# Redistribution of the x1 and x2 row scaling among the Vector, Pool and Scalar engines in the src0 pass, with the matching signals

A Trainium2 kernel in raw Bass, reviewed for correctness before it was run.

## The reference

~~~python
import numpy as np
import jax
import jax.numpy as jnp
def _softmax(x, axis=-1):
    return jax.nn.softmax(x, axis=axis)
def _gelu(x):
    return jax.nn.gelu(x, approximate=True)
def _silu(x):
    return jax.nn.silu(x)
def _sigmoid(x):
    return jax.nn.sigmoid(x)
def _layernorm(x, axis=-1, eps=1e-05):
    m = jnp.mean(x, axis=axis, keepdims=True)
    v = jnp.var(x, axis=axis, keepdims=True)
    return (x - m) / jnp.sqrt(v + eps)
def _scatter_add(tgt, idx, src, axis=0):
    return tgt.at[idx].add(src)
def _segment_sum(src, seg, n):
    return jax.ops.segment_sum(src, seg, n)
kernel_name = 'mk_gnn_resnorm_d4_gnn_r64_7ea0d1'
def setup_inputs(seed: int=0):
    np.random.seed(seed)
    _w = jnp.asarray
    def _rec_inputs():
        import jax
        import jax.numpy as jnp
        _gk = jax.random.key(seed)
        x = -0.000202 + 1 * jax.random.normal(jax.random.fold_in(_gk, 1), (100000, 128), jnp.float32)
        src = jax.random.randint(jax.random.fold_in(_gk, 2), (25000,), 0, 100000, jnp.int32)
        dst = jax.random.randint(jax.random.fold_in(_gk, 3), (25000,), 0, 100000, jnp.int32)
        _o = jnp.argsort(dst, stable=True)
        src = src[_o]
        dst = dst[_o]
        edge_attr3_10x16 = -6.74381e-05 + 0.999835 * jax.random.normal(jax.random.fold_in(_gk, 12), (25000, 10, 16), jnp.float32)
        edge_weight = jax.random.uniform(jax.random.fold_in(_gk, 14), (25000,), jnp.float32, 0.0, 1)
        return (x, src, dst, edge_attr3_10x16, edge_weight)
    x, src, dst, edge_attr3_10x16, edge_weight = _rec_inputs()
    def _L0_gnn_setup():
        import jax, jax.numpy as jnp
        import numpy as np
        LOG2 = 0.6931471805599453
        N_NODES = 50000
        N_EDGES = 500000
        NUM_HEADS = 10
        NUM_FILTERS = 16
        HIDDEN = 128
        key = jax.random.key(seed)
        ks = jax.random.split(key, 6)
        v = jax.random.normal(ks[0], (N_NODES, HIDDEN), dtype=jnp.float32)
        e = jax.random.normal(ks[1], (N_EDGES, NUM_HEADS, NUM_FILTERS), dtype=jnp.float32)
        edge_index = jax.random.randint(ks[2], (2, N_EDGES), 0, N_NODES, dtype=jnp.int64)
        d_in = NUM_HEADS * NUM_FILTERS
        W1 = jax.random.normal(ks[3], (HIDDEN, d_in), dtype=jnp.float32) * (1.0 / np.sqrt(d_in))
        b1 = jnp.zeros((HIDDEN,), dtype=jnp.float32)
        W2 = jax.random.normal(ks[4], (HIDDEN, HIDDEN), dtype=jnp.float32) * (1.0 / np.sqrt(HIDDEN))
        b2 = jnp.zeros((HIDDEN,), dtype=jnp.float32)
        return {'v': v, 'e': e, 'edge_index': edge_index, 'W1': W1, 'b1': b1, 'W2': W2, 'b2': b2}
    _L0_gnn_all = _L0_gnn_setup()
    _L0_gnn_in = {k: v for k, v in _L0_gnn_all.items() if k in ('W1', 'b1', 'W2', 'b2')}
    del _L0_gnn_all
    def _L1_gnn_setup():
        import jax, jax.numpy as jnp
        import numpy as np
        N_NODES = 50000
        N_EDGES = 12500
        D_IN = 128
        D_OUT = 128
        key = jax.random.key(seed)
        k = jax.random.split(key, 6)
        feat = jax.random.normal(k[0], (N_NODES, D_IN), dtype=jnp.float32)
        edge_weight = jax.random.uniform(k[1], (N_EDGES,), dtype=jnp.float32)
        src_idx = jax.random.randint(k[2], (N_EDGES,), 0, N_NODES, dtype=jnp.int32)
        dst_idx = jax.random.randint(k[3], (N_EDGES,), 0, N_NODES, dtype=jnp.int32)
        gain = float(np.sqrt(2.0))
        bound = gain * float(np.sqrt(6.0 / (D_IN + D_OUT)))
        W_self = jax.random.uniform(k[4], (D_OUT, D_IN), dtype=jnp.float32, minval=-bound, maxval=bound)
        W_neigh = jax.random.uniform(k[5], (D_OUT, D_IN), dtype=jnp.float32, minval=-bound, maxval=bound)
        b_self = jnp.zeros((D_OUT,), dtype=jnp.float32)
        b_neigh = jnp.zeros((D_OUT,), dtype=jnp.float32)
        return {'feat': feat, 'edge_weight': edge_weight, 'src_idx': src_idx, 'dst_idx': dst_idx, 'W_self': W_self, 'b_self': b_self, 'W_neigh': W_neigh, 'b_neigh': b_neigh}
    _L1_gnn_all = _L1_gnn_setup()
    _L1_gnn_in = {k: v for k, v in _L1_gnn_all.items() if k in ('W_self', 'b_self', 'W_neigh', 'b_neigh')}
    del _L1_gnn_all
    def _L2_gnn_setup():
        import jax, jax.numpy as jnp
        import numpy as np
        N_NODES = 100000
        N_EDGES = 25000
        F_IN = 128
        F_OUT = 128
        key = jax.random.key(seed)
        k1, k2, k3, k4, k5 = jax.random.split(key, 5)
        features = jax.random.normal(k1, (N_NODES, F_IN), dtype=jnp.float32)
        scale = float(np.sqrt(2.0 / (F_IN + F_OUT)))
        w_s = jax.random.normal(k2, (F_IN, F_OUT), dtype=jnp.float32) * scale
        w_n = jax.random.normal(k3, (F_IN, F_OUT), dtype=jnp.float32) * scale
        src = jax.random.randint(k4, (N_EDGES,), 0, N_NODES, dtype=jnp.int32)
        dst = jax.random.randint(k5, (N_EDGES,), 0, N_NODES, dtype=jnp.int32)
        return {'features': features, 'w_s': w_s, 'w_n': w_n, 'src': src, 'dst': dst}
    _L2_gnn_all = _L2_gnn_setup()
    _L2_gnn_in = {k: v for k, v in _L2_gnn_all.items() if k in ('w_s', 'w_n')}
    del _L2_gnn_all
    def _L3_gnn_setup():
        import jax, jax.numpy as jnp
        import numpy as np
        N_NODES = 30000
        IN_CH = 128
        HID_CH = 256
        K = 3
        N_EDGES = 7500
        def _norm_weights(edge_index, n):
            src, dst = (edge_index[0], edge_index[1])
            mask = src != dst
            ones = jnp.where(mask, 1.0, 0.0)
            deg = jax.ops.segment_sum(ones, src, num_segments=n)
            dis = jnp.where(deg > 0, deg ** (-0.5), 0.0)
            w = jnp.where(mask, -dis[src] * dis[dst], 0.0)
            return (src, dst, w)
        def _cheb_conv(x, src, dst, w, W, b, n):
            def lap(h):
                return jax.ops.segment_sum(w[:, None] * h[src], dst, num_segments=n)
            Tx_prev = x
            out = x @ W[0]
            if W.shape[0] > 1:
                Tx_cur = lap(x)
                out = out + Tx_cur @ W[1]
                for k in range(2, W.shape[0]):
                    Tx_next = 2.0 * lap(Tx_cur) - Tx_prev
                    out = out + Tx_next @ W[k]
                    Tx_prev, Tx_cur = (Tx_cur, Tx_next)
            return out + b
        key = jax.random.key(seed)
        k1, k2, k3, k4, k5, k6 = jax.random.split(key, 6)
        x = jax.random.normal(k1, (N_NODES, IN_CH), dtype=jnp.float32)
        edge_index = jax.random.randint(k2, (2, N_EDGES), 0, N_NODES, dtype=jnp.int64)
        s1 = (1.0 / (IN_CH * K)) ** 0.5
        s2 = (1.0 / (HID_CH * K)) ** 0.5
        W1 = jax.random.uniform(k3, (K, IN_CH, HID_CH), jnp.float32, -s1, s1)
        b1 = jax.random.uniform(k4, (HID_CH,), jnp.float32, -s1, s1)
        W2 = jax.random.uniform(k5, (K, HID_CH, IN_CH), jnp.float32, -s2, s2)
        b2 = jax.random.uniform(k6, (IN_CH,), jnp.float32, -s2, s2)
        return {'x': x, 'edge_index': edge_index, 'W1': W1, 'b1': b1, 'W2': W2, 'b2': b2}
    _L3_gnn_all = _L3_gnn_setup()
    _L3_gnn_in = {k: v for k, v in _L3_gnn_all.items() if k in ('W1', 'b1', 'W2', 'b2')}
    del _L3_gnn_all
    return {'x': x, 'src': src, 'dst': dst, 'edge_attr3_10x16': edge_attr3_10x16, 'edge_weight': edge_weight, 'L0_gnn_W1': _L0_gnn_in['W1'], 'L0_gnn_b1': _L0_gnn_in['b1'], 'L0_gnn_W2': _L0_gnn_in['W2'], 'L0_gnn_b2': _L0_gnn_in['b2'], 'L1_gnn_W_self': _L1_gnn_in['W_self'], 'L1_gnn_b_self': _L1_gnn_in['b_self'], 'L1_gnn_W_neigh': _L1_gnn_in['W_neigh'], 'L1_gnn_b_neigh': _L1_gnn_in['b_neigh'], 'L2_gnn_w_s': _L2_gnn_in['w_s'], 'L2_gnn_w_n': _L2_gnn_in['w_n'], 'L3_gnn_W1': _L3_gnn_in['W1'], 'L3_gnn_b1': _L3_gnn_in['b1'], 'L3_gnn_W2': _L3_gnn_in['W2'], 'L3_gnn_b2': _L3_gnn_in['b2']}
def reference(x, src, dst, edge_attr3_10x16, edge_weight, L0_gnn_W1, L0_gnn_b1, L0_gnn_W2, L0_gnn_b2, L1_gnn_W_self, L1_gnn_b_self, L1_gnn_W_neigh, L1_gnn_b_neigh, L2_gnn_w_s, L2_gnn_w_n, L3_gnn_W1, L3_gnn_b1, L3_gnn_W2, L3_gnn_b2):
    import jax
    import jax.numpy as jnp
    def _L0_gnn_ref(v, e, edge_index, W1, b1, W2, b2):
        import jax, jax.numpy as jnp
        import numpy as np
        LOG2 = 0.6931471805599453
        N_NODES = 50000
        N_EDGES = 500000
        NUM_HEADS = 10
        NUM_FILTERS = 16
        HIDDEN = 128
        i = edge_index[1]
        E = e.shape[0]
        e_flat = e.reshape(E, -1)
        agg = jax.ops.segment_sum(e_flat, i, num_segments=v.shape[0])
        h = agg @ W1.T + b1
        h = jax.nn.softplus(h) - LOG2
        h = h @ W2.T + b2
        return v + h
    def _L1_gnn_ref(feat, edge_weight, src_idx, dst_idx, W_self, b_self, W_neigh, b_neigh):
        import jax, jax.numpy as jnp
        import numpy as np
        N_NODES = 50000
        N_EDGES = 12500
        D_IN = 128
        D_OUT = 128
        msgs = feat[src_idx] * edge_weight[:, None]
        neigh = jax.ops.segment_sum(msgs, dst_idx, num_segments=feat.shape[0])
        ws = jax.ops.segment_sum(edge_weight, dst_idx, num_segments=feat.shape[0])
        h_neigh = neigh / jnp.maximum(ws, 1.0)[:, None]
        rst = (feat @ W_self.T + b_self + h_neigh @ W_neigh.T + b_neigh) / 2.0
        return rst
    def _L2_gnn_ref(features, w_s, w_n, src, dst):
        import jax, jax.numpy as jnp
        import numpy as np
        N_NODES = 100000
        N_EDGES = 25000
        F_IN = 128
        F_OUT = 128
        self_conv = features @ w_s
        nbr_conv = features @ w_n
        messages = nbr_conv[src]
        n = features.shape[0]
        agg = jax.ops.segment_sum(messages, dst, num_segments=n)
        return jax.nn.relu(self_conv + agg)
    def _L3_gnn_ref(x, edge_index, W1, b1, W2, b2):
        import jax, jax.numpy as jnp
        import numpy as np
        N_NODES = 30000
        IN_CH = 128
        HID_CH = 256
        K = 3
        N_EDGES = 7500
        def _norm_weights(edge_index, n):
            src, dst = (edge_index[0], edge_index[1])
            mask = src != dst
            ones = jnp.where(mask, 1.0, 0.0)
            deg = jax.ops.segment_sum(ones, src, num_segments=n)
            dis = jnp.where(deg > 0, deg ** (-0.5), 0.0)
            w = jnp.where(mask, -dis[src] * dis[dst], 0.0)
            return (src, dst, w)
        def _cheb_conv(x, src, dst, w, W, b, n):
            def lap(h):
                return jax.ops.segment_sum(w[:, None] * h[src], dst, num_segments=n)
            Tx_prev = x
            out = x @ W[0]
            if W.shape[0] > 1:
                Tx_cur = lap(x)
                out = out + Tx_cur @ W[1]
                for k in range(2, W.shape[0]):
                    Tx_next = 2.0 * lap(Tx_cur) - Tx_prev
                    out = out + Tx_next @ W[k]
                    Tx_prev, Tx_cur = (Tx_cur, Tx_next)
            return out + b
        n = x.shape[0]
        src, dst, w = _norm_weights(edge_index, n)
        h = jax.nn.relu(_cheb_conv(x, src, dst, w, W1, b1, n))
        return _cheb_conv(h, src, dst, w, W2, b2, n)
    edge_index = jnp.stack([src, dst])
    x = _layernorm(x + _L0_gnn_ref(x, edge_attr3_10x16, edge_index, L0_gnn_W1, L0_gnn_b1, L0_gnn_W2, L0_gnn_b2), axis=-1)
    x = _layernorm(x + _L1_gnn_ref(x, edge_weight, src, dst, L1_gnn_W_self, L1_gnn_b_self, L1_gnn_W_neigh, L1_gnn_b_neigh), axis=-1)
    x = _layernorm(x + _L2_gnn_ref(x, L2_gnn_w_s, L2_gnn_w_n, src, dst), axis=-1)
    x = _layernorm(x + _L3_gnn_ref(x, edge_index, L3_gnn_W1, L3_gnn_b1, L3_gnn_W2, L3_gnn_b2), axis=-1)
    return x
_drawn_inputs = setup_inputs
def setup_inputs(seed=0):
    import zlib
    import numpy as np
    out = dict(_drawn_inputs(seed))
    spreads = {'L0_gnn_b1': (0.0, 0.1),
     'L0_gnn_b2': (0.0, 0.1),
     'L1_gnn_b_self': (0.0, 0.1),
     'L1_gnn_b_neigh': (0.0, 0.1)}
    factors = {'L3_gnn_b1': 6.248}
    for name, (base, spread) in spreads.items():
        noise = np.random.default_rng([zlib.crc32(name.encode()), seed]).standard_normal(out[name].shape)
        drawn = base * np.exp(spread * noise) if base else spread * noise
        out[name] = jnp.asarray(drawn.astype(out[name].dtype))
    for name, factor in factors.items():
        out[name] = (out[name] * factor).astype(out[name].dtype)
    return out
~~~

## The kernel before

This version passed the check below.

Parts that the change does not touch are left out, as marked.

~~~python
from contextlib import ExitStack
import concourse.bass as bass
from concourse import mybir
F32 = mybir.dt.float32
F16 = mybir.dt.float16
I32 = mybir.dt.int32
U8 = mybir.dt.uint8
ALU = mybir.AluOpType
ACT = mybir.ActivationFunctionType
P = 128
NODES = 100000
EDGES = 25000
ATTR = 160
HID = 256
TILES = -(-EDGES // P)
QUADS = TILES // 4
SLOTS = TILES * P
FULL = EDGES // P
REST = EDGES - FULL * P
BLOCKS = -(-NODES // 512)
LAST_BLOCK = NODES - 512
PAD = 1 << 20
BINS = -(-NODES // P)
EPS = 1e-5
RING = 4
assert TILES == 4 * QUADS and QUADS % 2 == 1 and BLOCKS % 2 == 0
class Turn:
    def __init__(self, c):
        self.c, self.b, self.r = c, c & 1, c % RING
    def less(self, k):
        return Turn(self.c - k)
    def lin(self, scale, add=0):
        return scale * self.c + add
    def inside(self, n):
# ... lines 35 to 67 left out
def gnn_kernel(nc, x, src, dst, attr, ew, W1, b1, W2, b2, Wself, bself, Wneigh, bneigh, ws, wn, G1, gb1, G2, gb2, out):
    ctx = ExitStack()
    with ctx:
        def sb(name, shape, dt=F32):
            return ctx.enter_context(nc.sbuf_tensor(name, shape, dt))
        def sem(name):
            return ctx.enter_context(nc.semaphore(name))
        def dram(name, shape):
            return nc.dram_tensor(name, shape, F32).ap()
# ... lines 77 to 127 left out
        ps = ctx.enter_context(nc.psum_tensor("ps", [P, 8, 512], F32))
# ... lines 129 to 132 left out
        SELF, NEIGH = (5, 3), (7, 6)
        HALVES = ((6, 7), (3, 5))
        FIRST = (5, 7)
        def all4(row):
            return row.unsqueeze(1).to_broadcast([P, 4, row.shape[1]])
        turns = {"tgt0": QUADS, "src0": QUADS, "nodes": BLOCKS, "index": 0, "L1": QUADS, "L2": QUADS, "T1": QUADS,
                 "T2": QUADS, "LH": QUADS, "LU": QUADS}
        PASSES = list(turns)
        AGG = ["tgt0", "L1", "L2", "T1", "T2", "LH", "LU"]
        LATE = {"tgt0": 3, "L1": 1, "L2": 1, "T1": 1, "T2": 1, "LH": 1, "LU": 1}
# ... lines 143 to 145 left out
        def transfer(name, at_once=2, **n):
            return Transfer([sem(f"{name}_{j}") for j in range(at_once)], n, turns)
        x_gathered = transfer("x_gathered", tgt0=4, src0=4)
        attr_in = transfer("attr_in", RING, tgt0=1)
        out_scattered = transfer("out_scattered", RING, LU=4)
        x_in = transfer("x_in", nodes=1)
        xe_in = transfer("xe_in", RING, L1=1, L2=1, T1=1, LH=1, LU=1)
        pre_arrived = transfer("pre_arrived", T2=1)
        x3_in = transfer("x3_in", LU=1)
        rows_in = transfer("rows_in", RING, L1=4, L2=4, T1=4, T2=4, LH=4, LU=4)
        tail_in = sem("tail_in")
        dst_arrived = transfer("dst_arrived", tgt0=1)
        look_in = transfer("look_in", nodes=2)
        out_st = transfer("out_st", tgt0=1, src0=1, nodes=1)
        oe_st = transfer("oe_st", RING, L1=1, L2=1, T1=1, T2=1, LH=1)
        more_st = transfer("more_st", src0=1, T1=1, T2=1, LH=1)
        x3_st = transfer("x3_st", src0=1)
        h_st = transfer("h_st", src0=1)
        y0_made = signal("y0_made", "src0 nodes")
        x3_made = signal("x3_made", "src0 nodes")
        x3b_made = signal("x3b_made", "nodes")
        bn0, mv0, rs0, y1_made = (signal(n, "src0 nodes") for n in ("bn0", "mv0", "rs0", "y1_made"))
        u2_made, bn2, mv2, tv2, rs2 = (signal(n, "src0 nodes") for n in ("u2_made", "bn2", "mv2", "tv2", "rs2"))
        y3_made, bn3, mv3, rs3, off3_made, looked_up = (
            signal(n, "nodes") for n in ("y3_made", "bn3", "mv3", "rs3", "off3_made", "looked_up"))
        x1_made, rs1, x2_made, x2_most, h_biased, off2 = (
            signal(n, "src0") for n in ("x1_made", "rs1", "x2_made", "x2_most", "h_biased", "off2"))
        same_made, ew_put, ws_turned, ws_taken, ws_max = (
            signal(n, "tgt0") for n in ("same_made", "ew_put", "ws_turned", "ws_taken", "ws_max"))
        weighed = signal("weighed", "L1 T1 T2 LH LU")
        carried = signal("carried", {p: 2 if p in ("tgt0", "LH") else 1 for p in AGG})
        step = signal("step", {"tgt0": 2, "L1": 2, "L2": 1, "LU": 3})
        off_e = signal("off_e", "tgt0")
        bn_e, mv_e = signal("bn_e", "tgt0 L1 L2 LU"), signal("mv_e", "tgt0 L1 L2 LU")
        rs_e = signal("rs_e", "L1 L2 LU")
        out_made = signal("out_made", "tgt0 nodes L1 L2 LH LU")
        pre_added = signal("pre_added", "T2")
        y0T_kept, sd0, y1T_kept, squared, x3T_kept, sd2 = (
            signal(n, "src0 nodes") for n in ("y0T_kept", "sd0", "y1T_kept", "squared", "x3T_kept", "sd2"))
        sd1, h_kept = signal("sd1", "src0"), signal("h_kept", "src0 T2")
        sd3 = signal("sd3", "nodes")
        hidden = signal("hidden", {"nodes": 2, "T2": 1})
        softplus, ln_e = signal("softplus", {"tgt0": 4}), signal("ln_e", "tgt0")
        sd_e = signal("sd_e", "tgt0 L1 L2 LU")
        turned_kept = signal("turned_kept", "L1 L2 T1")
# ... lines 191 to 193 left out
        y0_turned, p1_made, y1_turned, p2_made, x3_turned, h_made = (
            signal(n, "src0 nodes") for n in ("y0_turned", "p1_made", "y1_turned", "p2_made", "x3_turned", "h_made"))
        p3_made = signal("p3_made", "nodes")
        summed = signal("summed", {p: 1 for p in AGG})
# ... lines 198 to 241 left out
        LOADS, EDGE_LOADS = 15, 12
        COUNTED = [c for c in range(TILES) if c % 3 == 0]
        PUT = [c for c in range(TILES) if c % 3 != 0]
        V_COLS, V_WEIGHTS, V_BTC, V_TABLE = 1, 2, 3, 4
        block = ctx.enter_context(nc.Block())
        @block.sync
        def _(sp):
# ... lines 249 to 285 left out
            def edge_pass(p, state=None, store=None):
# ... lines 287 to 307 left out
                def turn(g):
# ... lines 309 to 321 left out
                    if p == "T1":
                        pre_kept.wait(sp, p, g)
                        sp.dma_start(one(h_pre, g), hb[:, g.b].rearrange("p k d -> p (k d)")).then_inc(more_st.of(g), 16)
                    if p == "T2":
                        h_kept.wait(sp, p, g)
                        sp.dma_start(quad_of(state_h, g), hb[:, g.b]).then_inc(more_st.of(g), 16)
                    if p == "LH":
                        u_kept.wait(sp, p, g)
                        sp.dma_start(quad_of(lap2, g), y1[:, g.b]).then_inc(more_st.of(g), 16)
                enter(sp, p)
                for c in range(3):
# ... lines 333 to 337 left out
                if p in more_st.n:
                    more_st.wait_all(sp, p)
                leave(sp)
            def attr_load(g):
                if not g.inside(QUADS):
                    return
                summed.wait(sp, "tgt0", g, back=RING)
# ... lines 345 to 352 left out
            def dst_load(g):
                if not g.inside(QUADS):
                    return
                same_made.wait(sp, "tgt0", g, back=2)
# ... lines 357 to 359 left out
                    .then_inc(dst_arrived.of(g), 16)
            def tgt0_turn(g):
                attr_load(g.less(-3))
                dst_load(g.less(-2))
                g = g.less(LATE["tgt0"])
                if not g.inside(QUADS):
                    return
                out_made.wait(sp, "tgt0", g)
                sp.dma_start(quad_of(state1, g), outb[:, g.b]).then_inc(out_st.of(g), 16)
            enter(sp, "tgt0")
            dst_load(Turn(0))
            dst_load(Turn(1))
            for c in range(3):
                attr_load(Turn(c))
            run_turns(QUADS, LATE["tgt0"], tgt0_turn)
            out_st.wait_all(sp, "tgt0")
            leave(sp)
            def src0_turn(g):
                for signal_, g_, t, buf, tr in ((x1_made, g, state1, outb, out_st), (x2_made, g.less(1), state2, x3b, more_st),
                                                (x3_made, g.less(2), state3, x3, x3_st), (h_kept, g.less(4), state_h, hb, h_st)):
                    if g_.inside(QUADS):
                        signal_.wait(sp, "src0", g_)
                        if signal_ is x2_made:
                            x2_most.wait(sp, "src0", g_)
                        sp.dma_start(quad_of(t, g_, 1), buf[:, g_.b]).then_inc(tr.of(g_), 16)
            enter(sp, "src0")
            run_turns(QUADS, 4, src0_turn)
            for tr in (out_st, more_st, x3_st, h_st):
                tr.wait_all(sp, "src0")
            leave(sp)
            def x_load(g):
                if g.inside(BLOCKS):
                    y0_made.wait(sp, "nodes", g, back=2)
                    sp.dma_start(xin[:, g.b], block_of(x, g)).then_inc(x_in.of(g), 16)
            def nodes_turn(g):
                x_load(g.less(-2))
                g5 = g.less(5)
                if g5.inside(BLOCKS):
                    out_made.wait(sp, "nodes", g5)
                    if g5.c == BLOCKS - 1:
                        out_st.wait(sp, "nodes", g5, back=1)
                    sp.dma_start(block_of(out, g5), outb[:, g5.b]).then_inc(out_st.of(g5), 16)
            enter(sp, "nodes")
            x_load(Turn(0))
            x_load(Turn(1))
            run_turns(BLOCKS, 5, nodes_turn)
            out_st.wait_all(sp, "nodes")
            leave(sp)
            skip(sp, "index")
            edge_pass("L1", state1, store=state2)
            edge_pass("L2", state2, store=state3)
            edge_pass("T1", state3, store=lap1)
            edge_pass("T2", store=near_out)
# ... lines 413 to 415 left out
        def _(pool):
            gp = nc.gpsimd
            gp.memset(zeros[:, :], 0.0).then_inc(pstep, 1)
            gp.memset(ident[:, :], 0.0)
            gp.memset(W1Tb[:, :], 0.0)
            gp.memset(zero_i[:, :], 0)
            gp.memset(put_back, 0.0)
            gp.memset(ones[:, :], 1.0).then_inc(pstep, 1)
            for n, v in enumerate((EPS / 4, EPS, EPS * EPS, 0.5)):
                gp.memset(consts[:, n:n + 1], v)
# ... lines 426 to 431 left out
            gp.iota(s_i, pattern=[[0, TILES]], base=0, channel_multiplier=1)
            gp.iota(flat(u2)[:, 0:BINS].bitcast(I32), pattern=[[1, BINS]], base=0, channel_multiplier=0).then_inc(pstep, 1)
            pool.wait_ge(pstep, 4)
            gp.drain().then_inc(fixed, 1)
            pool.wait_ge(put_zeroed, 16)
            pool.wait_ge(vstep, V_COLS)
            for c in PUT:
                gp.indirect_dma_start(out=node_put, in_=put_code[:, c:c + 1], in_offset=None, bounds_check=P * BINS - 1,
                                      oob_is_err=False,
                                      out_offset=bass.IndirectOffsetOnAxis(ap=put_row[:, c:c + 1], axis=0))\
                    .then_inc(code_put, 16)
            leave(pool)
            def gather(p, g, table_, index, dest, at, width, arrived, waits):
                for s, back in waits:
                    s.wait(pool, p, g, back=back)
                for k in range(4):
                    c = 4 * g.c + k
                    gp.indirect_dma_start(out=dest[:, at, k, 0:width], out_offset=None, in_=table_,
                                          in_offset=bass.IndirectOffsetOnAxis(ap=index[:, c:c + 1], axis=0))\
                        .then_inc(arrived.of(g), 16)
            enter(pool, "tgt0")
            def put_weights(g):
                if not g.inside(QUADS):
                    return
                summed.wait(pool, "tgt0", g, back=RING)
                gp.tensor_copy(rows[:, g.r, :, ATTR:ATTR + 1], ew_col[:, 4 * g.c:4 * g.c + 4].unsqueeze(2))\
                    .then_inc(ew_put.sem, 1)
            def tgt0_turn(g):
                if g.c == QUADS - 4:
                    last = g.less(-3)
                    summed.wait(pool, "tgt0", last, back=RING)
                    gp.memset(rows[:, last.r, 3, 0:ATTR], 0.0).then_inc(zeroed, 1)
                put_weights(g.less(-3))
                gather("tgt0", g, x, dst_g, xin, g.b, P, x_gathered, [(step, 2)])
            for c in range(3):
                put_weights(Turn(c))
            run_turns(QUADS, 0, tgt0_turn)
            leave(pool)
            def make_y0(p, g):
                (x_in if p == "nodes" else x_gathered).wait(pool, p, g)
                y0_turned.wait(pool, p, g, back=2)
                bn0.wait(pool, p, g, back=2)
                if p == "src0":
                    x1_made.wait(pool, p, g, back=2)
                gp.tensor_tensor(y0[:, g.b], xin[:, g.b], all4(c0h[:, :]), ALU.add).then_inc(y0_made.sem, 1)
            def row_pass(p, n, meanwhile):
                def turn(g):
                    next_, g1, g2, g3 = g.less(-1), g.less(1), g.less(2), g.less(3)
                    if next_.inside(n):
                        make_y0(p, next_)
                    if p == "nodes" and g3.inside(n):
                        x3_made.wait(pool, p, g3)
                        y3_made.wait(pool, p, g3, back=2)
                        gp.tensor_tensor(x3b[:, g3.b], x3[:, g3.b], all4(gb2_row[:, :]), ALU.add).then_inc(x3b_made.sem, 1)
                    meanwhile(g)
                    if p == "src0" and g1.inside(n):
                        rs1.wait(pool, p, g1)
                        more_st.wait(pool, p, g1, back=2)
                        gp.tensor_scalar(x3b[:, g1.b, 3, :], y1[:, g1.b, 3, :], rs[:, 1, g1.b, 3:4], None, ALU.mult)\
                            .then_inc(x2_made.sem, 1)
                    if p == "nodes" and g2.inside(n):
                        x3_turned.wait(pool, p, g2, back=2)
                        x3b_made.wait(pool, p, g2, back=2)
                        rs2.wait(pool, p, g2)
                        for k in range(4):
                            i = gp.tensor_scalar(x3[:, g2.b, k, :], u2[:, g2.b, k, :], negm[:, g2.b, k:k + 1],
                                                 rs[:, 2, g2.b, k:k + 1], ALU.add, ALU.mult)
                        i.then_inc(x3_made.sem, 1)
                return turn
            def src_rows(g):
                g = g.less(-3)
                if g.inside(QUADS):
                    gather("src0", g, x, src_g, xin, g.b, P, x_gathered, [(y0_made, 2)])
            enter(pool, "src0")
            for c in range(2):
                gather("src0", Turn(c), x, src_g, xin, c, P, x_gathered, [])
            make_y0("src0", Turn(0))
            gather("src0", Turn(2), x, src_g, xin, 0, P, x_gathered, [(y0_made, 2)])
            run_turns(QUADS, 4, row_pass("src0", QUADS, src_rows))
            leave(pool)
            def look(g):
                if g.inside(BLOCKS):
                    look_in.wait(pool, "nodes", g, back=2)
                    looked_up.wait(pool, "nodes", g, back=2)
                    for j in range(2):
                        gp.indirect_dma_start(out=lk[:, g.b, 2 * j:2 * j + 2], out_offset=None, in_=node_table,
                                              in_offset=bass.IndirectOffsetOnAxis(ap=look_idx[:, g.c, j:j + 1], axis=0))\
                            .then_inc(look_in.of(g), 16)
# ... lines 520 to 547 left out
            LEAD = 3
# ... lines 549 to 554 left out
        def _(dve):
# ... lines 556 to 653 left out
            leave(dve)
            def dev(n, b, k):
                return rs[:, n, b, k:k + 1]
            def edge_pass(p):
# ... lines 658 to 694 left out
                def norm(g):
                    sd_e.wait(dve, p, g)
                    v.reciprocal(rs[:, 0, g.b, :], sd[:, 0, g.b, :]).then_inc(rs_e.sem, 1)
                    if p == "L1":
                        return
# ... lines 700 to 708 left out
                def turn(g):
# ... lines 710 to 715 left out
                    if p == "tgt0" and g3.inside(QUADS):
                        sd_e.wait(dve, p, g3)
                        v.scalar_tensor_tensor(off3[:, g3.b, :], mv[:, 0, g3.b, :, 0], -1.0, rs[:, 0, g3.b, :],
                                               ALU.mult, ALU.mult).then_inc(off_e.sem, 1)
# ... lines 720 to 736 left out
                def finish(g):
# ... lines 738 to 759 left out
                    elif p == "LU":
# ... lines 761 to 764 left out
                        turned.wait(dve, p, g)
                        stepped(v.tensor_tensor(y1[:, g.b], bank(4), gb_in[:, g.b], ALU.add), g, 3)
                        moments(g)
                    elif p == "LH":
# ... lines 769 to 782 left out
            def aggregate(n, b, s):
                for k in range(4):
                    i = v.bn_aggr(mv[:, n, b, k, :], bn[:, n, k, :])
                i.then_inc(s.sem, 1)
            def row_pass(p, n):
                nodes = p == "nodes"
                def turn(g):
                    g1, g2, g3, g4, g5 = (g.less(k) for k in (1, 2, 3, 4, 5))
                    i0, i1, i2, i3 = (t.inside(n) for t in (g, g1, g2, g3))
                    i4, i5 = (nodes and t.inside(n) for t in (g4, g5))
                    if i0:
                        y0_made.wait(dve, p, g)
                        stats(0, y0[:, g.b], bn0)
                    if i5:
                        sd3.wait(dve, p, g5)
                        out_made.wait(dve, p, g5, back=2)
                        v.reciprocal(rs[:, 3, g5.b, :], sd[:, 3, g5.b, :]).then_inc(rs3.sem, 1)
                    if i0:
                        bn0.wait(dve, p, g)
                        aggregate(0, g.b, mv0)
                    if i5:
                        rs3.wait(dve, p, g5)
                        v.scalar_tensor_tensor(off3[:, g5.b, :], mv[:, 2, g5.b, :, 0], -1.0, rs[:, 3, g5.b, :],
                                               ALU.mult, ALU.mult).then_inc(off3_made.sem, 1)
                    if i2:
                        sd2.wait(dve, p, g2)
                        x3_made.wait(dve, p, g2, back=2)
                        v.reciprocal(rs[:, 2, g2.b, :], sd[:, 2, g2.b, :]).then_inc(rs2.sem, 1)
                    if i2 and not nodes:
                        rs2.wait(dve, p, g2)
                        v.tensor_tensor(off3[:, g2.b, :], negm[:, g2.b, :], rs[:, 2, g2.b, :], ALU.mult).then_inc(off2.sem, 1)
                    if nodes and i1:
                        look_in.wait(dve, p, g1)
                        v.tensor_scalar(looked[:, bass.ds(g1.lin(1), 1), :].rearrange("p a c -> p (a c)"), lk[:, g1.b, :],
                                        1.0, None, ALU.mult).then_inc(looked_up.sem, 1)
                    if i0:
                        sd0.wait(dve, p, g)
                        v.reciprocal(rs[:, 0, g.b, :], sd[:, 0, g.b, :]).then_inc(rs0.sem, 1)
                        rs0.wait(dve, p, g)
                        p1_made.wait(dve, p, g)
                        y1_turned.wait(dve, p, g, back=2)
                        squared.wait(dve, p, g, back=2)
                        if not nodes:
                            x2_made.wait(dve, p, g, back=2)
                        for k in range(4):
                            i = v.scalar_tensor_tensor(y1[:, g.b, k, :], bank(3)[:, k, :], dev(0, g.b, k), b1c[:, :],
                                                       ALU.mult, ALU.add)
                        i.then_inc(y1_made.sem, 1)
                        if not nodes:
                            out_st.wait(dve, p, g, back=2)
                            for k in range(4):
                                i = v.tensor_scalar(outb[:, g.b, k, :], y0[:, g.b, k, :], mv[:, 0, g.b, k, 0:1],
                                                    dev(0, g.b, k), ALU.subtract, ALU.mult)
                            i.then_inc(x1_made.sem, 1)
                    if i1:
                        p2_made.wait(dve, p, g1)
                        y1_made.wait(dve, p, g1)
                        x3_made.wait(dve, p, g1, back=2)
                        v.scalar_tensor_tensor(u2[:, g1.b], bank(4), 0.0, y1[:, g1.b], ALU.max, ALU.add)\
                            .then_inc(u2_made.sem, 1)
                    if i4:
                        p3_made.wait(dve, p, g4)
                        x3b_made.wait(dve, p, g4)
                        out_made.wait(dve, p, g4, back=2)
                        v.tensor_tensor(y3[:, g4.b], bank(7), x3b[:, g4.b], ALU.add).then_inc(y3_made.sem, 1)
                    if i1:
                        u2_made.wait(dve, p, g1)
                        stats(1, u2[:, g1.b], bn2)
                    if i4:
                        y3_made.wait(dve, p, g4)
                        stats(2, y3[:, g4.b], bn3)
                    if i1:
                        bn2.wait(dve, p, g1)
                        aggregate(1, g1.b, mv2)
                    if i4:
                        bn3.wait(dve, p, g4)
                        aggregate(2, g4.b, mv3)
                    if i1:
                        mv2.wait(dve, p, g1)
                        v.tensor_scalar(negm[:, g1.b, :], mv[:, 1, g1.b, :, 0], -1.0, None, ALU.mult)
                        squared.wait(dve, p, g1)
                        v.scalar_tensor_tensor(tmpv[:, g1.b, :], ssum[:, g1.b, :], EPS / P, mv[:, 1, g1.b, :, 1],
                                               ALU.mult, ALU.add).then_inc(tv2.sem, 1)
                        if not nodes:
                            sd1.wait(dve, p, g1)
                            v.reciprocal(rs[:, 1, g1.b, :], sd[:, 1, g1.b, :]).then_inc(rs1.sem, 1)
                            rs1.wait(dve, p, g1)
                            more_st.wait(dve, p, g1, back=2)
                            for k in range(3):
                                i = v.tensor_scalar(x3b[:, g1.b, k, :], y1[:, g1.b, k, :], dev(1, g1.b, k), None, ALU.mult)
                            i.then_inc(x2_most.sem, 1)
                    if i3 and not nodes:
                        h_made.wait(dve, p, g3)
                        h_st.wait(dve, p, g3, back=2)
                        v.tensor_tensor(hb[:, g3.b], wide(5), all4(gb1_row[:, :]), ALU.add).then_inc(h_biased.sem, 1)
                enter(dve, p)
                run_turns(n, 5, turn)
            row_pass("src0", QUADS)
            leave(dve)
            row_pass("nodes", BLOCKS)
            leave(dve)
            enter(dve, "index")
            code, dis_s, dis_d = looked[:, :, 0], looked[:, :, 1], looked[:, :, 3]
            link(v.tensor_tensor(lap_w[:, :], dis_s, dis_d, ALU.mult))
            link(v.scalar_tensor_tensor(lap_w[:, :], lap_w[:, :], -1.0, mask[:, :], ALU.mult, ALU.mult))
            v.tensor_scalar(has, code, float(P), None, ALU.is_ge)
            link(v.tensor_scalar(t_f, code, float(P), -float(P), ALU.max, ALU.add))
            link(v.tensor_copy(s2_i, t_f))
            v.tensor_scalar(t_i, s2_i, 0x7FFFFE00, None, ALU.bitwise_and)
# ... lines 892 to 895 left out
            for r in (rows_of_src, rows_of_lap):
                link(v.tensor_tensor(nxt_f, src_f, r[:, :], ALU.subtract))
                link(v.tensor_tensor(nxt_f, nxt_f, has, ALU.mult))
                link(v.tensor_tensor(r[:, :], nxt_f, r[:, :], ALU.add))
# ... lines 900 to 903 left out
        def _(act):
# ... lines 905 to 908 left out
            act.wait_ge(alink, 1)
            a.activation(sp_col[:, :], sp_col[:, :], ACT.Exp, scale=-1.0).then_inc(alink, 1)
            act.wait_ge(alink, 2)
            a.activation(sp_col[:, :], sp_col[:, :], ACT.Ln, scale=0.5, bias=HALF).then_inc(astep, 1)
            act.wait_ge(roots_in, 1)
            a.activation(flat(x3)[:, 0:BINS], flat(x3)[:, 0:BINS], ACT.Sqrt).then_inc(astep, 1)
            leave(act)
            def keep(p, g, kept, made, free, out_ap, bk):
                made.wait(act, p, g)
                for s, back in free:
                    s.wait(act, p, g, back=back)
                a.activation(out_ap, bank(bk), ACT.Copy).then_inc(kept.sem, 1)
            def root(p, g, s, made, out_ap, in_ap, bias, scale=1.0):
                made.wait(act, p, g)
                a.activation(out_ap, in_ap, ACT.Sqrt, scale=scale, bias=bias).then_inc(s.sem, 1)
            def edge_pass(p, weight=None):
                width = HID if p == "LH" else P
# ... lines 926 to 933 left out
                def softplus_of(g):
# ... lines 935 to 939 left out
                    softplus.wait(act, p, g, k=1)
                    a.activation(log, log, ACT.Exp, scale=-1.0).then_inc(softplus.sem, 1)
                    softplus.wait(act, p, g, k=3)
                    a.activation(log, log, ACT.Ln, scale=0.5, bias=HALF).then_inc(softplus.sem, 1)
                def norm_of(g):
                    off_e.wait(act, p, g)
                    out_st.wait(act, p, g, back=2)
                    for k in range(4):
                        i = a.activation(outb[:, g.b, k, :], y1[:, g.b, k, :], ACT.Identity, bias=off3[:, g.b, k:k + 1],
                                         scale=rs[:, 0, g.b, k:k + 1])
                    i.then_inc(out_made.sem, 1)
                def root_of(g):
                    mv_e.wait(act, p, g)
                    a.activation(sd[:, 0, g.b, :], mv[:, 0, g.b, :, 1], ACT.Ln, bias=EPS4).then_inc(ln_e.sem, 1)
                    ln_e.wait(act, p, g)
                    a.activation(rs[:, 0, g.b, :], sd[:, 0, g.b, :], ACT.Exp, scale=-0.5).then_inc(sd_e.sem, 1)
                def turn(g):
                    g1, g2, g3 = g.less(1), g.less(2), g.less(3)
# ... lines 958 to 971 left out
                    if p == "T1" and g1.inside(QUADS):
                        first_product.wait(act, p, g1)
                        more_st.wait(act, p, g1, back=2)
                        half = hb[:, g1.b].rearrange("p k d -> p (k d)").rearrange("p (j c) -> p j c", j=2)
                        for j in range(2):
                            i = a.activation(half[:, j, :], ps[:, HALVES[g1.b][j], :], ACT.Identity, bias=gb1_col[:, j:j + 1])
                        i.then_inc(pre_kept.sem, 1)
                    if p == "T2" and g1.inside(QUADS):
                        product.wait(act, p, g1)
                        oe_st.wait(act, p, g1, back=RING)
                        a.activation(oe[:, g1.r], bank(5), ACT.Copy).then_inc(near_kept.sem, 1)
                        h_turned.wait(act, p, g1)
                        more_st.wait(act, p, g1, back=2)
                        a.activation(hb[:, g1.b], wide(2), ACT.Copy).then_inc(h_kept.sem, 1)
                    if p in sd_e.per and g1.inside(QUADS):
                        root(p, g1, sd_e, mv_e, sd[:, 0, g1.b, :], mv[:, 0, g1.b, :, 1], EPS1)
                    if p == "LU":
                        weigh(g.less(-2))
                    if p == "L1" and g1.inside(QUADS):
                        rs_e.wait(act, p, g1)
                        oe_st.wait(act, p, g1, back=RING)
                        for k in range(4):
                            i = a.activation(oe[:, g1.r, k, :], y1[:, g1.b, k, :], ACT.Copy, scale=rs[:, 0, g1.b, k:k + 1])
                        i.then_inc(out_made.sem, 1)
                def take(g):
                    if p in ("L1", "L2"):
                        keep(p, g, turned_kept, turned, [(product, 1)], yTa[:, :, :], 4)
                    if p == "T1":
                        keep(p, g, turned_kept, turned, [(first_product, 1)], yTa[:, :, :], 4)
                        lap_turned.wait(act, p, g)
                        oe_st.wait(act, p, g, back=RING)
                        a.activation(oe[:, g.r], bank(2), ACT.Copy).then_inc(lap_kept.sem, 1)
                    if p == "T2":
                        pre_added.wait(act, p, g)
                        a.activation(flat(hTs[g.b]), flat(hTs[g.b]), ACT.Relu).then_inc(hidden.sem, 1)
                    if p == "LH":
                        product.wait(act, p, g)
                        more_st.wait(act, p, g, back=2)
                        a.activation(y1[:, g.b], bank(7), ACT.Copy).then_inc(u_kept.sem, 1)
                enter(act, p)
                if p == "tgt0":
                    a.preload_act_table_set("natural_log_exp_and_others")
                weigh(Turn(0))
                weigh(Turn(1))
                run_turns(QUADS, LATE[p], turn)
                leave(act)
            edge_pass("tgt0")
            def row_pass(p, n):
                nodes = p == "nodes"
                def turn(g):
                    g1, g2, g3, g4, g5 = (g.less(k) for k in (1, 2, 3, 4, 5))
                    if g.inside(n):
                        keep(p, g, y0T_kept, y0_turned, [(p1_made, 1)], yTa[:, :, :], 0)
                    if nodes and g5.inside(n):
                        root(p, g5, sd3, mv3, sd[:, 3, g5.b, :], mv[:, 2, g5.b, :, 1], EPS1)
                    if g1.inside(n):
                        keep(p, g1, y1T_kept, y1_turned, [(p2_made, 1)], yTb[:, :, :], 1)
                    if g4.inside(n) and nodes:
                        h_made.wait(act, p, g4)
                        p3_made.wait(act, p, g4, back=1)
                        for j in range(2):
                            a.activation(hT[:, j], bank(5 + j), ACT.Relu, bias=gb1_col[:, j:j + 1])\
                                .then_inc(hidden.sem, 1)
                    if g2.inside(n):
                        root(p, g2, sd2, tv2, sd[:, 2, g2.b, :], tmpv[:, g2.b, :], EPS2)
                    if g.inside(n):
                        root(p, g, sd0, mv0, sd[:, 0, g.b, :], mv[:, 0, g.b, :, 1], EPS4)
                    if g3.inside(n):
                        keep(p, g3, x3T_kept, x3_turned, [(h_made, 1)], yTc[:, :, :], 2)
                    if g1.inside(n):
                        y1_made.wait(act, p, g1)
                        tv2.wait(act, p, g1, back=2)
                        squared.wait(act, p, g1, back=1)
                        for k in range(4):
                            i = a.activation(unused[:, k, :], y1[:, g1.b, k, :], ACT.Square, accum_out=ssum[:, g1.b, k:k + 1])
                        i.then_inc(squared.sem, 1)
                        if not nodes:
                            squared.wait(act, p, g1)
                            a.activation(sd[:, 1, g1.b, :], ssum[:, g1.b, :], ACT.Sqrt, scale=1.0 / P, bias=EPS1)\
                                .then_inc(sd1.sem, 1)
                    if g2.inside(n) and not nodes:
                        off2.wait(act, p, g2)
                        x3_turned.wait(act, p, g2, back=2)
                        x3_st.wait(act, p, g2, back=2)
                        for k in range(4):
                            i = a.activation(x3[:, g2.b, k, :], u2[:, g2.b, k, :], ACT.Identity, bias=off3[:, g2.b, k:k + 1],
                                             scale=rs[:, 2, g2.b, k:k + 1])
                        i.then_inc(x3_made.sem, 1)
                    if g4.inside(n) and not nodes:
                        h_biased.wait(act, p, g4)
                        a.activation(hb[:, g4.b], hb[:, g4.b], ACT.Relu).then_inc(h_kept.sem, 1)
                    if nodes and g5.inside(n):
                        off3_made.wait(act, p, g5)
                        out_st.wait(act, p, g5, back=2)
                        for k in range(4):
                            i = a.activation(outb[:, g5.b, k, :], y3[:, g5.b, k, :], ACT.Identity,
# ... lines 1068 to 1080 left out
        def _(pe):
# ... lines 1082 to 1228 left out
            def row_pass(p, n):
                nodes = p == "nodes"
                def turn(g):
# ... lines 1232 to 1240 left out
                    if g3.inside(n):
                        x3_made.wait(pe, p, g3)
                        x3T_kept.wait(pe, p, g3, back=1)
                        turn4(p, g3, x3_turned, x3[:, g3.b], 2)
                    if g.inside(n):
# ... lines 1246 to 1263 left out
                    if g3.inside(n):
                        x3T_kept.wait(pe, p, g3)
                        if nodes:
                            hidden.wait(pe, p, g3, back=1)
                            for j in range(2):
                                i = t.matmul(ps[:, 5 + j, :], G02[:, j * P:(j + 1) * P], yTc[:].rearrange("p k d -> p (k d)"),
                                             start=True, stop=True)
                        else:
                            h_biased.wait(pe, p, g3, back=1)
                            for k in range(4):
                                i = t.matmul(wide(5)[:, k, :], yTc[:, k, :], G02[:, :], start=True, stop=True)
# ... lines 1275 to 1283 left out
_INS = ["x", "src", "dst", "edge_attr3_10x16", "edge_weight", "L0_gnn_W1", "L0_gnn_b1", "L0_gnn_W2", "L0_gnn_b2",
        "L1_gnn_W_self", "L1_gnn_b_self", "L1_gnn_W_neigh", "L1_gnn_b_neigh", "L2_gnn_w_s", "L2_gnn_w_n",
        "L3_gnn_W1", "L3_gnn_b1", "L3_gnn_W2", "L3_gnn_b2"]
def kernel(**inputs):
# ... lines 1288 to 1293 left out
    for name in _INS:
# ... lines 1295 to 1298 left out
        args.append(nc.dram_tensor(f"in_{name}_dram", a.shape, _mybir.dt.from_np(a.dtype), kind="ExternalInput").ap())
    args.append(nc.dram_tensor("out_0_dram", (NODES, P), _mybir.dt.float32, kind="ExternalOutput").ap())
# ... lines 1301 to 1304 left out
~~~

## The change

The src0 pass recomputes the normalised rows of the first three layers for gathered source nodes, and the Vector engine carries most of that work. The change takes the x2 scaling (`x3b = y1 * rs1`) off Vector and Pool. It gives all four row groups to the Scalar engine one turn later, as `ACT.Copy` with a per-partition scale. Pool, freed from its x2 quarter, takes the fourth row group of x1 instead, so Vector does three x1 groups and no x2. Signals follow the work: `x1_most` (Vector) and `x1_made` (Pool) together release the x1 store, and `x2_made` (Scalar) alone releases the x2 store.

~~~diff
--- before.py
+++ after.py
@@ -167,10 +167,10 @@
         bn0, mv0, rs0, y1_made = (signal(n, "src0 nodes") for n in ("bn0", "mv0", "rs0", "y1_made"))
         u2_made, bn2, mv2, tv2, rs2 = (signal(n, "src0 nodes") for n in ("u2_made", "bn2", "mv2", "tv2", "rs2"))
         y3_made, bn3, mv3, rs3, off3_made, looked_up = (
             signal(n, "nodes") for n in ("y3_made", "bn3", "mv3", "rs3", "off3_made", "looked_up"))
-        x1_made, rs1, x2_made, x2_most, h_biased, off2 = (
-            signal(n, "src0") for n in ("x1_made", "rs1", "x2_made", "x2_most", "h_biased", "off2"))
+        x1_made, x1_most, rs1, x2_made, h_biased, off2 = (
+            signal(n, "src0") for n in ("x1_made", "x1_most", "rs1", "x2_made", "h_biased", "off2"))
         same_made, ew_put, ws_turned, ws_taken, ws_max = (
             signal(n, "tgt0") for n in ("same_made", "ew_put", "ws_turned", "ws_taken", "ws_max"))
         weighed = signal("weighed", "L1 T1 T2 LH LU")
         carried = signal("carried", {p: 2 if p in ("tgt0", "LH") else 1 for p in AGG})
@@ -374,14 +374,14 @@
             run_turns(QUADS, LATE["tgt0"], tgt0_turn)
             out_st.wait_all(sp, "tgt0")
             leave(sp)
             def src0_turn(g):
-                for signal_, g_, t, buf, tr in ((x1_made, g, state1, outb, out_st), (x2_made, g.less(1), state2, x3b, more_st),
+                for signal_, g_, t, buf, tr in ((x1_made, g, state1, outb, out_st), (x2_made, g.less(2), state2, x3b, more_st),
                                                 (x3_made, g.less(2), state3, x3, x3_st), (h_kept, g.less(4), state_h, hb, h_st)):
                     if g_.inside(QUADS):
                         signal_.wait(sp, "src0", g_)
-                        if signal_ is x2_made:
-                            x2_most.wait(sp, "src0", g_)
+                        if signal_ is x1_made:
+                            x1_most.wait(sp, "src0", g_)
                         sp.dma_start(quad_of(t, g_, 1), buf[:, g_.b]).then_inc(tr.of(g_), 16)
             enter(sp, "src0")
             run_turns(QUADS, 4, src0_turn)
             for tr in (out_st, more_st, x3_st, h_st):
@@ -471,25 +471,25 @@
                 (x_in if p == "nodes" else x_gathered).wait(pool, p, g)
                 y0_turned.wait(pool, p, g, back=2)
                 bn0.wait(pool, p, g, back=2)
                 if p == "src0":
-                    x1_made.wait(pool, p, g, back=2)
+                    x1_most.wait(pool, p, g, back=2)
                 gp.tensor_tensor(y0[:, g.b], xin[:, g.b], all4(c0h[:, :]), ALU.add).then_inc(y0_made.sem, 1)
             def row_pass(p, n, meanwhile):
                 def turn(g):
-                    next_, g1, g2, g3 = g.less(-1), g.less(1), g.less(2), g.less(3)
+                    next_, g2, g3 = g.less(-1), g.less(2), g.less(3)
                     if next_.inside(n):
                         make_y0(p, next_)
                     if p == "nodes" and g3.inside(n):
                         x3_made.wait(pool, p, g3)
                         y3_made.wait(pool, p, g3, back=2)
                         gp.tensor_tensor(x3b[:, g3.b], x3[:, g3.b], all4(gb2_row[:, :]), ALU.add).then_inc(x3b_made.sem, 1)
                     meanwhile(g)
-                    if p == "src0" and g1.inside(n):
-                        rs1.wait(pool, p, g1)
-                        more_st.wait(pool, p, g1, back=2)
-                        gp.tensor_scalar(x3b[:, g1.b, 3, :], y1[:, g1.b, 3, :], rs[:, 1, g1.b, 3:4], None, ALU.mult)\
-                            .then_inc(x2_made.sem, 1)
+                    if p == "src0" and g.inside(n):
+                        rs0.wait(pool, p, g)
+                        out_st.wait(pool, p, g, back=2)
+                        gp.tensor_scalar(outb[:, g.b, 3, :], y0[:, g.b, 3, :], mv[:, 0, g.b, 3, 0:1], rs[:, 0, g.b, 3:4],
+                                         ALU.subtract, ALU.mult).then_inc(x1_made.sem, 1)
                     if p == "nodes" and g2.inside(n):
                         x3_turned.wait(pool, p, g2, back=2)
                         x3b_made.wait(pool, p, g2, back=2)
                         rs2.wait(pool, p, g2)
@@ -798,8 +798,10 @@
                         out_made.wait(dve, p, g5, back=2)
                         v.reciprocal(rs[:, 3, g5.b, :], sd[:, 3, g5.b, :]).then_inc(rs3.sem, 1)
                     if i0:
                         bn0.wait(dve, p, g)
+                        if not nodes:
+                            x1_made.wait(dve, p, g, back=2)
                         aggregate(0, g.b, mv0)
                     if i5:
                         rs3.wait(dve, p, g5)
                         v.scalar_tensor_tensor(off3[:, g5.b, :], mv[:, 2, g5.b, :, 0], -1.0, rs[:, 3, g5.b, :],
@@ -829,12 +831,12 @@
                                                        ALU.mult, ALU.add)
                         i.then_inc(y1_made.sem, 1)
                         if not nodes:
                             out_st.wait(dve, p, g, back=2)
-                            for k in range(4):
+                            for k in range(3):
                                 i = v.tensor_scalar(outb[:, g.b, k, :], y0[:, g.b, k, :], mv[:, 0, g.b, k, 0:1],
                                                     dev(0, g.b, k), ALU.subtract, ALU.mult)
-                            i.then_inc(x1_made.sem, 1)
+                            i.then_inc(x1_most.sem, 1)
                     if i1:
                         p2_made.wait(dve, p, g1)
                         y1_made.wait(dve, p, g1)
                         x3_made.wait(dve, p, g1, back=2)
@@ -865,13 +867,8 @@
                                                ALU.mult, ALU.add).then_inc(tv2.sem, 1)
                         if not nodes:
                             sd1.wait(dve, p, g1)
                             v.reciprocal(rs[:, 1, g1.b, :], sd[:, 1, g1.b, :]).then_inc(rs1.sem, 1)
-                            rs1.wait(dve, p, g1)
-                            more_st.wait(dve, p, g1, back=2)
-                            for k in range(3):
-                                i = v.tensor_scalar(x3b[:, g1.b, k, :], y1[:, g1.b, k, :], dev(1, g1.b, k), None, ALU.mult)
-                            i.then_inc(x2_most.sem, 1)
                     if i3 and not nodes:
                         h_made.wait(dve, p, g3)
                         h_st.wait(dve, p, g3, back=2)
                         v.tensor_tensor(hb[:, g3.b], wide(5), all4(gb1_row[:, :]), ALU.add).then_inc(h_biased.sem, 1)
@@ -1025,8 +1022,14 @@
                     if nodes and g5.inside(n):
                         root(p, g5, sd3, mv3, sd[:, 3, g5.b, :], mv[:, 2, g5.b, :, 1], EPS1)
                     if g1.inside(n):
                         keep(p, g1, y1T_kept, y1_turned, [(p2_made, 1)], yTb[:, :, :], 1)
+                    if not nodes and g2.inside(n):
+                        rs1.wait(act, p, g2)
+                        more_st.wait(act, p, g2, back=2)
+                        for k in range(4):
+                            i = a.activation(x3b[:, g2.b, k, :], y1[:, g2.b, k, :], ACT.Copy, scale=rs[:, 1, g2.b, k:k + 1])
+                        i.then_inc(x2_made.sem, 1)
                     if g4.inside(n) and nodes:
                         h_made.wait(act, p, g4)
                         p3_made.wait(act, p, g4, back=1)
                         for j in range(2):
~~~

## The check

The check is the build for the chip, then a run in the instruction-level simulator with its race detector on. The run must end, and the outputs must be finite and agree with the reference within bounds. The ways it can end:

A. it passes
B. a data race: two accesses to the same memory (SBUF, PSUM or DRAM) that nothing orders, a PSUM bank conflict among them
C. a semaphore race: a wait that different increments can meet, or an increment or clear that is not ordered with a wait and can change what the wait sees
D. deadlock or hang: instructions wait on each other for ever, whether the build finds the cycle, the simulator stops, or the run times out
E. NaN or inf turns up in an output or on the way
F. wrong values: finite, but they differ from the reference by more than the check allows
G. a read of memory that was never written or still holds another tile's data, or an access out of bounds
H. the build refuses the kernel: no space, an operand or instruction that the hardware rules do not allow, or a check of the builder such as low-precision accumulation
I. the chip stops the program with an error

## The review, before the run

Turn t below means one trip of the src0 loop; QUADS = 49.

**`y0` (least trusted).**
- Pool writes it in `make_y0(g)`, during turn g-1. Readers are PE, the Vector stats, Vector x1 (k 0..2) and now Pool x1 (k = 3).
- `make_y0` waits `y0_turned`, `bn0` and `x1_most`, all back=2. The Pool reader of g-2 has no wait.
- Nothing covers it indirectly. Gather g was issued in turn g-3, and the other three waits come from PE and Vector work that does not depend on Pool's x1(g-2).
- Only Pool program order separates x1(g-2), the last Pool op of turn g-2, from `make_y0(g)`, the first of turn g-1.
- This is a write after a read on one engine, on the same partitions. The Trainium skill's GPSIMD Engine Reference says each core starts the next instruction after finishing its own share, and warns only about partitions that another core wrote. Each core here overwrites only rows it has itself finished reading, so the values are safe.
- The remaining risk is a detector that wants a semaphore even for this. The nodes pass does wait on Pool's own `x3b_made` before rewriting `x3`, but an earlier Pool wait on `x3_made` already covers that case, so it proves nothing either way.

**Pool x1, read after write.** `rs0.wait(pool, p, g)` implies sd0, mv0, bn0 and `y0_made(g)`, so `y0`, `mv[:, 0]` and `rs[:, 0]` are all complete.

**`mv[:, 0]` and `rs[:, 0]` reuse.** Vector's new `x1_made.wait(dve, p, g, back=2)` precedes `aggregate(0, ...)`. The rs0 reciprocal comes later in Vector order, so both buffers are protected from Pool's read of g-2.

**`outb`.** Vector writes groups 0..2 and Pool writes group 3, which are disjoint. Each waits `out_st` back=2. SP waits both `x1_made` and `x1_most` before the store, so each of the two `out_st` semaphores has one store in flight and no later increment can satisfy an earlier wait.

**`x3b`.** Only Scalar writes it in src0, after `more_st.wait(act, p, g2, back=2)`. SP stores it after `x2_made` at `g.less(2)`.

**`y1` and `rs[:, 1]`.** Scalar reads them for t-2 in its turn t, after `rs1`, which Vector signals after y1(t-2). Vector overwrites `y1` in turn t after `x2_made.wait(dve, p, g, back=2)`. `rs1(t-1)` overwrites the slot read by x2(t-3), whose `x2_made` Vector awaited in turn t-1. On the tail trip t = 49, x2(46) was awaited in turn 48.

**Lost indirect order.** Vector no longer waits on its own `rs1`, but no longer reads it either. Scalar's rewrite of `sd[:, 1]` stays covered by tv2(t-2) and the new rs1(t-2) wait.

**Deadlock.**
- Scalar x2(t-2) needs rs1(t-2), from the end of Vector turn t-1, and more_st(t-4), from SP turn t-2.
- Vector y1(t) needs x2_made(t-2) from Scalar turn t. Scalar reaches it after work that already stood ahead of sd0(t), which Vector needs anyway.
- Vector's aggregate(t) needs Pool x1(t-2), which needs rs0(t-2) and out_st(t-4).
- Every edge leads to an earlier turn or an earlier step, so there is no cycle.

**Counts.** Each of `x1_made`, `x1_most` and `x2_made` is incremented once per turn by one engine, 49 in all. SP's four tail turns cover `less(2)`. `x2_most` is gone from every visible use, and the total number of signals is unchanged.

**Legality and numerics.** Pool already runs `tensor_scalar` with two pointer scalars for `x3`. Scalar already runs `ACT.Copy` with a pointer scale in L1. The Trainium skill's ScalarE: Activation LUTs page lists copy in every table set, so the neighbouring Sqrt work needs no extra switch. The formulas are unchanged. `g1` is dropped from Pool's turn and has no other use there.

**Hidden lines.** The pass barriers (`enter`, `leave`) are not shown. SP still drains `more_st` and `out_st` before it leaves.

Chances: A 0.68, B 0.22, C 0.02, D 0.03, E 0.01, F 0.01, G 0.01, H 0.02, I 0.00.
Forecast: A.

## The result

The version failed with a data race.

~~~text
RaceCondition: Single-core race (core 0)
WRITE(y0) without proper synchronization with prior op READ(y0) which is Pool instruction #416, but this WRITE is only synchronized with Pool instructions through #411.
Prior Instruction I-4314 :  PL TensorScalarPtr wait:S[rs0]>=1 out=[dt.float32@outb_set+384:[[1024, 128], [1, 128]]] in=[dt.float32@y0_set+384:[[1024, 128], [1, 128]], dt.float32@mv_set+6:[[48, 128], [1, 1]], dt.float32@rs_set+3:[[32, 128], [1, 1]]] op0=AluOpType.subtract reverse0=False op1=AluOpType.mult reverse1=False apply_transpose=False is_tensor_scalar_addr=False is_scalar_tensor_tensor=False is_tensor_tensor_scan=False negate_second_output=False  update:S[x1_made]++1
Current Instruction I-4319 :  PL TensorTensor wait:S[x1_most]>=1 out=[dt.float32@y0_set:[[1024, 128], [1, 512]]] in=[dt.float32@xin_set:[[1024, 128], [1, 512]], dt.float32@c0h_set:[[128, 128], [0, 4], [1, 128]]] op=AluOpType.add  update:S[y0_made]++1
~~~

## The repair

A later version passed the same check. Against the failing version:

~~~diff
--- before.py
+++ after.py
@@ -467,18 +467,19 @@
                 put_weights(Turn(c))
             run_turns(QUADS, 0, tgt0_turn)
             leave(pool)
             def make_y0(p, g):
                 (x_in if p == "nodes" else x_gathered).wait(pool, p, g)
                 y0_turned.wait(pool, p, g, back=2)
                 bn0.wait(pool, p, g, back=2)
                 if p == "src0":
                     x1_most.wait(pool, p, g, back=2)
+                    x1_made.wait(pool, p, g, back=2)
                 gp.tensor_tensor(y0[:, g.b], xin[:, g.b], all4(c0h[:, :]), ALU.add).then_inc(y0_made.sem, 1)
             def row_pass(p, n, meanwhile):
                 def turn(g):
                     next_, g2, g3 = g.less(-1), g.less(2), g.less(3)
                     if next_.inside(n):
                         make_y0(p, next_)
                     if p == "nodes" and g3.inside(n):
                         x3_made.wait(pool, p, g3)
                         y3_made.wait(pool, p, g3, back=2)
~~~

## Why

The change gives Pool a new read of `y0`. In the src0 pass Pool now computes the fourth row group of x1: `gp.tensor_scalar(outb[:, g.b, 3, :], y0[:, g.b, 3, :], ...)`, which signals `x1_made`. Pool is also the engine that writes `y0`, in `make_y0`. `y0` has two slots picked by `g.b`, so `make_y0(g)` overwrites the slot that x1 of turn g-2 read.

Before the change all four x1 groups ran on Vector. The wait `x1_made.wait(pool, p, g, back=2)` in `make_y0` then covered every x1 reader of the old slot. The change turns that line into `x1_most.wait(pool, p, g, back=2)`, which covers only Vector's groups 0 to 2. No wait covers the reader of group 3.

The message matches this trip by trip.
- The prior instruction reads `y0_set+384`. That is slot 0, group 3 (3 × 128), and it waits `rs0` >= 1. `rs0` gains one per turn and src0 is the first pass that uses it, so this is x1 of turn 0.
- The current instruction writes `y0_set` at offset 0 for 512 elements, which is all of slot 0. It waits `x1_most` >= 1. With back=2 that is `make_y0` of turn 2, issued at the start of loop turn 1.
- In src0, x1 is the last Pool operation of turn 0 and this write is the first of turn 1.

The checker says the write is ordered only after Pool instructions through #411, while the read is #416. None of the other waits of `make_y0(2)` depends on Pool's x1(0):
- `x_gathered` follows the gather that Pool issued before the turns began.
- `y0_turned` and `bn0` of turn 0 need only `y0` itself.
- `x1_most` of turn 0 is Vector's work.

The gap agrees with the code if waits are not numbered. Turn 0 issues `make_y0(1)`, four gathers, then x1(0), which would make `make_y0(1)` #411. The gathers of turn 3 wait on `y0_made` with back=2, so Pool already knows that write is complete. That numbering is an inference.

Other waits on `x1_made` do cover Pool's x1. The change adds one on Vector before `aggregate(0, ...)` rewrites `mv`, and SP keeps its wait on it before storing `outb`. Only the source operand `y0` was left out.

The repair is one line in `make_y0`: `x1_made.wait(pool, p, g, back=2)`, beside the `x1_most` wait. `x1_made` rises when Pool's x1 completes, so the write now follows the end of the read. Both waits are needed, because Vector still reads groups 0 to 2. The new wait cannot lock up, since the x1 it waits for stands earlier in Pool's own order.

This supplies the missing order rather than hiding the report. The diff has no other changed line, and the repaired version passed the whole check. The `outb`, `x3b`, `y1`, `rs` and `mv` waits of the change therefore needed no repair.

The runs do not show whether the failing version ever computes a wrong value. It stopped at the race.

## On a chip

Probably only the checker objects; nothing here was run on a chip. The Trainium skill's GPSIMD Engine Reference says a Pool core starts its next instruction once it has finished its share of the last, and warns of partitions that a different core wrote; here each core rewrites only `y0` rows that it has itself read.

## The review in hindsight

The review found the exact place and the exact mechanism. It named `y0` as least trusted, saw that "The Pool reader of g-2 has no wait", and showed that "Nothing covers it indirectly". It gave B 0.22 and still forecast A.

The step that went wrong was the move from "the values are safe" to a likely pass. The check includes a race detector, so the question was whether an ordering existed that the detector counts. The review named a stricter detector as the remaining risk, but held it likely, without evidence, that Pool program order would count.

It set aside the nodes-pass wait on `x3b_made` as proving nothing, and rightly: the wait on `x3_made` of the turn before, a later Pool instruction, already covers that read. Scalar's `squared.wait(act, p, g1, back=1)` before its own rewrite of `unused` settles no more, because the `tv2` wait for g2 earlier in that turn covers it: Vector signals `tv2` after waiting for the same `squared`. Such waits show at most a habit of waiting on an engine's own signal before reusing a buffer. The GPSIMD page the review cited also says that completion of one Pool instruction does not hold back the next.

Its checks of `outb`, `mv`, `x3b`, `y1`, deadlock and counts agree with the one-line repair that passed.

## What to carry to other kernels

When work moves to another engine, list every operand the moved instruction reads as well as what it writes, and find the wait that holds off the next writer of each. If a signal is split in two, check at every old wait on it whether both halves are needed, even where the new reader runs on the same engine as the writer. The race detector here did not accept Pool program order between a read and the following overwrite; a wait on the reader's own completion signal satisfied it.
